# A change to a kernel

A Trainium2 kernel in raw Bass. Each change is traced through the code before it is run; then its result is given, and at the end why.

## The inputs

From the reference program:

~~~python
kernel_name = 'mk_gnn_ffn_d1_gnn_r8_1ee2d4'
~~~

The reference program's inputs, by name, type and shape:

~~~text
x: float32 [1250, 512]
src: int32 [41250]
dst: int32 [41250]
L0_gnn_wc: float32 [512, 512]
L0_gnn_wn: float32 [512, 512]
L0_gnn_bias: float32 [512]
L0_ffn_Wr: float32 [512, 8]
L0_ffn_br: float32 [8]
L0_ffn_W1: float32 [8, 512, 512]
L0_ffn_b1: float32 [8, 512]
L0_ffn_W2: float32 [8, 512, 512]
L0_ffn_b2: float32 [8, 512]
~~~

## The kernel

This version passes the check below. Parts that the changes do not touch are left out, as marked.

~~~python
import numpy as np
import concourse.bass as bass
from concourse import mybir
from contextlib import ExitStack
P = 128
H = 512
KC = H // P
N = 1250
E_EDGES = 41250
NEXP = 8
NT = -(-N // P)
LAST = N - (NT - 1) * P
NS = NT * P
ET = -(-E_EDGES // P)
TPC = 33
ETP = NT * TPC
GRP = 3
NG = TPC // GRP
SB = NT
MARGIN = 12
WIN = 28
WC = WIN * SB
QN = 32
QB = P // QN
QC = QN * SB
ROW = H + 2
TOKT = (N - NEXP) // P + NEXP
SLOTS = TOKT * P
PAD_SRC, PAD_DST = 16384, 8192
N_PAD_EDGES = ETP * P - E_EDGES
EPS = 1e-5
HB = NT // 2
TURN = 4
ROUNDS = -(-SB // TURN)
NPAY = 6
POOL_HOTS = 3
AHEAD = 4
ADJ_EXACT = 2048
ACT_TILES = [r for r in range(TPC) if (r + 1) * 20 // TPC > r * 20 // TPC]
ACT_TILES_0 = [r for r in range(TPC) if r % 8]
BASE = [P * r // TPC - MARGIN for r in range(TPC)]
def segments(r):
    out, d = [], BASE[r]
    while d < BASE[r] + WIN:
        c, q = d // P, d % P // QN
        end = min(BASE[r] + WIN, (d // QN + 1) * QN)
        out.append((c, q, (d - BASE[r]) * SB, (end - d) * SB, d % QN * SB))
        d = end
    return out
OPEN = {}
CLOSE = {}
for _r in range(TPC):
    for _c, _q, _, _, _ in segments(_r):
        OPEN.setdefault((_c, _q), _r)
        CLOSE[(_c, _q)] = _r
T_ID = 0
T_IOTA = T_ID + P
T_BASE = T_IOTA + WC // 2
T_EARLY = T_BASE + P
T_TRI = T_BASE + ETP
T_SMALL = T_TRI + P
T_PAD = T_SMALL + TOKT
T_PAY = T_PAD + NT
T_PLACE = T_PAY + NT * NPAY
T_DIFF = T_PLACE + NT * NEXP
T_TRI8 = T_DIFF + P
T_COLS = T_TRI8 + NEXP * NEXP
T_WIDE = HB * P
def tables():
    t = np.zeros((P, T_COLS + T_WIDE), np.float32)
    p = np.arange(P)
    t[:, T_ID:T_ID + P] = np.eye(P)
    t[:, T_TRI:T_TRI + P] = p[:, None] < p[None, :]
    t[:, T_IOTA:T_BASE] = np.arange(WC, dtype=np.float16).view(np.float32)
    t[:, T_SMALL:T_PAD] = np.arange(TOKT)
    t[:, T_BASE:T_BASE + ETP] = [SB * (P * i + b) for i in range(NT) for b in BASE]
    tok = P * np.arange(NT)[None, :] + p[:, None]
    t[:, T_PAD:T_PAD + NT] = tok >= N
    pay = np.zeros((P, NT, NPAY))
    pay[:, :, 0], pay[:, :, 1], pay[:, :, 2] = (tok - tok % P) * (tok < N), p[:, None] * (tok < N), tok < N
    t[:, T_PAY:T_PAY + NT * NPAY] = pay.reshape(P, -1)
    t[:, T_PLACE:T_DIFF] = (np.arange(NEXP) + NEXP - 1 + 8 * NEXP * (tok >= N)[:, :, None]).reshape(P, -1)
    d = np.eye(P) / 2 - np.eye(P, k=-1) / 2
    d[0, P - 1] = 0.5
    t[:, T_DIFF:T_DIFF + P] = d
    t[:, T_TRI8:T_COLS] = np.tril(np.ones((NEXP, NEXP)), -1).reshape(-1)
    t[:, T_COLS:] = np.arange(T_WIDE)
    return t
def wait_for(eng, sem, n):
    if not isinstance(n, int) or n > 0:
        eng.wait_ge(sem, n)
class Chain:
    def __init__(self, eng, sem, base=0):
        self.eng, self.sem, self.base, self.n = eng, sem, base, 0
    def link(self, ins):
        self.n += 1
        ins.then_inc(self.sem, 1)
        self.eng.wait_ge(self.sem, self.base + self.n)
def build(nc, x, src, dst, wc, wn, bias, Wr, br, W1, b1, W2, b2, tab, out):
    f32, bf16, f16, i32 = mybir.dt.float32, mybir.dt.bfloat16, mybir.dt.float16, mybir.dt.int32
    f32r = mybir.dt.float32r
    ALU, ACT, AX = mybir.AluOpType, mybir.ActivationFunctionType, mybir.AxisListType.X
    beta_rows = nc.dram_tensor("beta_rows", (NS, H), f32, kind="Internal").ap()
    node_rows = nc.dram_tensor("node_rows", (NS, ROW), f32, kind="Internal").ap()
    ctx = ExitStack()
    with ctx:
        def sb(name, shape, dt):
            return ctx.enter_context(nc.sbuf_tensor(name, shape, dt))
        def pb(name, shape, dt=f32):
            return ctx.enter_context(nc.psum_tensor(name, shape, dt))
        def sem(name):
            return ctx.enter_context(nc.semaphore(name))
        OH = P + WC
        with nc.sbuf_tensor("beta", [P, 2, NT, H], f32r) as beta:
            with nc.sbuf_tensor("ring", [P, TPC, OH], bf16) as ring:
                with nc.sbuf_tensor("lists", [P, 4 * ETP], f32) as lists:
# ... lines 117 to 121 left out
        with nc.sbuf_tensor("adj", [P, NT, NS], f16) as adj:
            with nc.sbuf_tensor("w_graph", [P, 2, KC, H], f32) as w_graph:
                pass
            with nc.sbuf_tensor("lhs", [P, 2, NT, P], f32r) as lhs:
# ... lines 126 to 137 left out
        X = xrow[:, :].rearrange("p (i c) -> p i c", i=NT)
# ... lines 139 to 158 left out
        onesb = sb("onesb", [P, P], bf16)
        onesf = sb("onesf", [P, P], f32)
        r0 = W1_LATE * KC * H
        raw = w1_sb[:, r0:r0 + 2 * 3 * P].bitcast(i32).rearrange("p (a c) -> p a c", a=2)
        rawf = w1_sb[:, r0 + 6 * P:r0 + 12 * P].rearrange("p (a c) -> p a c", a=2)
        lane_i = w1_sb[:, r0 + 12 * P:r0 + 15 * P].bitcast(i32)
        block_i = w1_sb[:, r0 + 16 * P:r0 + 19 * P].bitcast(i32)
# ... lines 166 to 190 left out
        def carve(n):
            used[0] += n
            assert used[0] <= NT * NS // 2 + 2 * KC * H
            return mid[:, used[0] - n:used[0]]
# ... lines 195 to 198 left out
        before = sb("before", [P, NEXP, NEXP], f32)
# ... lines 200 to 218 left out
        bankA = [pb(f"bankA{q}", [P, H]) for q in range(QB)]
# ... lines 220 to 235 left out
        S = {n: sem(n) for n in names}
# ... lines 237 to 240 left out
        def s(name):
            return S[name]
# ... lines 243 to 246 left out
        def _(sp):
            sp.dma_start(X[:, 0, 0:H], x[0:P, :]).then_inc(x_loaded[0], 16)
            def load_edges(c):
                for a, ids in enumerate((src, dst)):
                    sp.dma_start(raw[:, a, c * P:(c + 1) * P],
                                 ids[c * P * P:(c + 1) * P * P].rearrange("(t e) -> t e", e=P)).then_inc(edges_loaded[c], 16)
            def load_last_edges():
                full = (E_EDGES - 2 * P * P) // P
                at = (2 * P + full) * P
                sp.wait_ge(s("edge_pads_set"), 1)
                for a, ids in enumerate((src, dst)):
                    sp.dma_start(raw[0:full, a, 2 * P:3 * P],
                                 ids[2 * P * P:at].rearrange("(t e) -> t e", e=P)).then_inc(edges_loaded[2], 16)
                    sp.dma_start(raw[full:full + 1, a, 2 * P:2 * P + E_EDGES - at],
                                 ids[at:E_EDGES].rearrange("(t e) -> t e", t=1)).then_inc(edges_loaded[2], 16)
            load_edges(0)
            for c in range(KC):
# ... lines 264 to 277 left out
            def after_ring():
                for e in range(W1_LATE):
                    sp.dma_start(w1v[:, e], W1[e].rearrange("(k p) n -> p k n", p=P)).then_inc(s("w1_loaded"), 16)
                for e in range(W2_LATE, NEXP):
                    sp.dma_start(w2v[:, e], W2[e].rearrange("(k p) n -> p k n", p=P)).then_inc(s("w2_loaded"), 16)
            sp.wait_ge(s("flag_ready"), 1)
            slow = sp.value_load(flag_i[0:1, 0:1], min_val=0, max_val=1 << 30)
            def store_rows():
                with sp.Fori(0, NT) as i:
                    sp.wait_ge(s("x1_kept"), i + 1)
                    sp.wait_ge(s("rows_kept"), i + 1)
                    sp.dma_start(node_rows[bass.ds(i * P, P), :],
                                 X[:, bass.ds(i, 1), :].squeeze(1)).then_inc(s("rows_stored"), 16)
# ... lines 291 to 296 left out
                def store_beta(i):
                    sp.wait_ge(s("beta_whole"), i + 1)
                    sp.dma_start(beta_rows[bass.ds(i * P, P), :], whole_beta).then_inc(s("beta_stored"), 16)
# ... lines 300 to 305 left out
                if e == W2_LATE - 1:
                    sp.wait_ge(rows_got[AHEAD - 1], 16)
                sp.dma_start(w2v[:, e], W2[e].rearrange("(k p) n -> p k n", p=P)).then_inc(s("w2_loaded"), 16)
            sp.wait_ge(s("rows_stored"), 16 * NT)
            sp.dma_start(b2_b, b2.rearrange("e n -> (e n)").partition_broadcast(P)).then_inc(s("b2_loaded"), 16)
            sp.wait_ge(s("y_stored"), 16 * TOKT)
        @block.gpsimd
        def _(pool):
            pool.memset(eps[:, :], EPS).then_inc(s("consts_ready"), 1)
            pool.memset(raw[:, 0, 2 * P:3 * P], PAD_SRC)
            pool.memset(raw[:, 1, 2 * P:3 * P], PAD_DST).then_inc(s("edge_pads_set"), 1)
            pool.memset(onesb[:, :], 1.0)
            pool.memset(onesf[:, :], 1.0).then_inc(s("consts_ready"), 1)
            pool.wait_ge(s("wc_loaded"), 16)
            pool.dma_start(tabs[:, T_EARLY:T_COLS], tab[:, T_EARLY:T_COLS]).then_inc(s("more_tables"), 16)
            pool.dma_start(bias_b[:, :], bias.partition_broadcast(P)).then_inc(s("small_loaded"), 16)
            pool.dma_start(br_b[:, :], br.partition_broadcast(P)).then_inc(s("small_loaded"), 16)
            pool.dma_start(wr_sb[:, :, :], Wr.rearrange("(k p) n -> p k n", p=P)).then_inc(s("small_loaded"), 16)
            pool.dma_start(b1_rows[:, :], b1.rearrange("e (c p) -> (e c) p", p=P)).then_inc(s("small_loaded"), 16)
            def take_wait(took, col):
                pool.tensor_tensor(taker[:, col:col + 1], eps[:, :], eps[:, :], ALU.add).then_inc(took, 1)
            last_node, last_beta = pool.to_reg(N - 1), pool.to_reg(NS - 1)
            pool.wait_ge(s("small_loaded"), 64)
            with pool.Fori(0, NT) as i:
                pool.wait_ge(s("xn_ready"), i + 1)
                pool.tensor_tensor(X[:, bass.ds(i, 1), 0:H].squeeze(1), X[:, bass.ds(i, 1), 0:H].squeeze(1),
                                   bias_b[:, :], ALU.add).then_inc(s("bias_added"), 1)
            pool.wait_ge(s("flag_ready"), 1)
            slow = pool.value_load(flag_i[0:1, 0:1], min_val=0, max_val=1 << 30)
            with pool.If(slow == 0):
                pool.nop()
            with pool.Else():
                pool.wait_ge(s("beta_stored"), 16 * NT)
                pool.wait_ge(s("slow_lists"), 2)
                def gather(t, h):
                    wait_for(pool, s("edge_summed"), t + h * ETP)
                    pool.tensor_copy(gather_col[:, :], gather_at[:, bass.ds(t, 1)]).then_inc(s("col_ready"), 1)
                    wait_for(pool, s("took_slow"), t + h * ETP)
                    pool.wait_ge(s("col_ready"), t + (h * ETP + 1))
                    take_wait(s("took_slow"), 2)
                    pool.indirect_dma_start(got_row, None, beta_rows,
                                            bass.IndirectOffsetOnAxis(ap=gather_col[:, :], axis=0),
                                            bounds_check=last_beta, oob_is_err=False).then_inc(s("got_rows"), 16)
# ... lines 349 to 354 left out
            for i in range(POOL_HOTS):
                last = pool.tensor_scalar(lane_hot[:, i, :], iota16[:, 0:P], slot_lane_f[:, i:i + 1], None, ALU.is_equal)
            last.then_inc(s("lanes_ready"), 1)
            pool.wait_ge(s("rows_stored"), 16 * NT)
            pool.wait_ge(s("nodes_ready"), 1)
            for j in range(TOKT):
                pool.indirect_dma_start(rows[:, j, :], None, node_rows,
                                        bass.IndirectOffsetOnAxis(ap=node_i[:, j:j + 1], axis=0),
                                        bounds_check=last_beta, oob_is_err=False
                                        ).then_inc(rows_got[j] if j < AHEAD else s("later_rows"), 16)
            def store_result(j):
                wait_for(pool, s("took"), j)
                pool.wait_ge(s("y_ready"), j + 1)
                take_wait(s("took"), 1)
                pool.indirect_dma_start(out, bass.IndirectOffsetOnAxis(ap=row_at[:, :], axis=0), y_out, None,
                                        bounds_check=last_node, oob_is_err=False).then_inc(s("y_stored"), 16)
            store_result(0)
# ... lines 372 to 374 left out
        def _(act):
            def bank_evac(c, q):
                nc.scalar.activation(chunk[:, :, q * QN:(q + 1) * QN],
                                     bankA[q][:, 0:QC].rearrange("p (d s) -> p s d", s=SB), ACT.Copy,
                                     accum_out=bank_sums[:, bass.ds(c * QB + q, 1)]).then_inc(s("bank_out"), 1)
            def turned_evac(c, k):
                n = min(TURN, SB - k * TURN) * P
                act.wait_ge(s("turned"), c * ROUNDS + (k + 1))
                nc.scalar.copy(adj[:, bass.ds(c, 1), k * TURN * P:k * TURN * P + n].squeeze(1),
                               bankR[:, 0:n]).then_inc(s("turned_out"), 1)
            def widen(i, par, d0=0, d1=NT):
                nc.scalar.copy(lhs[:, par, d0:d1, :], adj[:, d0:d1, bass.ds(i * P, P)]).then_inc(s("lhs_ready"), 1)
            def stairs(i, g, first):
                if not first:
                    act.wait_ge(s("tiles_done"), i * NG + (g + 1 - NG))
                for r in range(g * GRP, (g + 1) * GRP):
                    if r in (ACT_TILES_0 if first else ACT_TILES):
                        last = nc.scalar.activation(ring[:, r, 0:P], iota16[:, 0:P], ACT.Sign, scale=-1.0,
                                                    bias=lane_half[:, bass.ds(i * TPC + r, 1)])
                last.then_inc(s("stairs_ready"), 1)
            def root(i):
                act.wait_ge(s("var_ready"), i + 1)
                nc.scalar.activation(std[:, :], mv[:, 1:2], ACT.Sqrt, bias=eps[:, 0:1]).then_inc(s("std_ready"), 1)
            def xT_copy(i):
                act.wait_ge(s("xT_turned"), i + 1)
                nc.scalar.copy(xT[:, :], bankT[:, :]).then_inc(s("xT_ready"), 1)
            act.dma_start(tabs[:, 0:T_EARLY], tab[:, 0:T_EARLY]).then_inc(s("tables_loaded"), 16)
            act.wait_ge(s("consts_ready"), 1)
            nc.scalar.activation(taker[:, 1:2], eps[:, 0:1], ACT.Sqrt)
            root(0)
            def lanes(c0, c1):
                act.wait_ge(s("edges_turned"), c1)
                nc.scalar.copy(lane_half[:, c0 * P:min(c1 * P, ETP)],
                               bankR[:, 0:min(c1 * P, ETP) - c0 * P]).then_inc(s("lanes_out"), 1)
            def body(i, first=False, final=False):
                def bank(q):
                    act.wait_ge(s("tiles_done"), i * NG + (CLOSE[(0, q)] // GRP + 1))
                    bank_evac(i, q)
                if first:
                    lanes(0, 1)
                    xT_copy(0)
                    act.wait_ge(s("lanes_out"), 1)
                    for g in range(4):
                        stairs(i, g, first)
                else:
                    if not final:
                        root(i + 1)
                    act.wait_ge(s("alpha_done"), i)
                    xT_copy(i)
                    act.wait_ge(s("tiles_done"), i * NG + (CLOSE[(-1, QB - 1)] // GRP + 1))
                    bank_evac(i - 1, QB - 1)
                    for g in range(2, 5):
                        stairs(i, g, first)
                    turned_evac(i - 1, 0)
                    stairs(i, 5, first)
                act.wait_ge(s("beta_done"), i + 1)
                nc.scalar.copy(beta[:, 0, bass.ds(i, 1), :].squeeze(1), bankB[:, :]).then_inc(s("beta_hi"), 1)
                if first:
                    lanes(1, 3)
                    stairs(i, 4, first)
                    stairs(i, 5, first)
                stairs(i, 6, first)
                if first:
                    root(1)
                if not first:
                    turned_evac(i - 1, 1)
                stairs(i, 7, first)
                stairs(i, 8, first)
                stairs(i, 9, first)
                stairs(i, 10, first)
                if not first:
                    turned_evac(i - 1, 2)
                if final:
                    act.wait_ge(s("alpha_done"), NT)
                    act.wait_ge(s("turned_out"), ROUNDS * (NT - 1))
                    widen(0, 0, 0, NT - 1)
                bank(0)
                bank(1)
                if first:
                    act.wait_ge(s("lanes_out"), 2)
                if not final:
                    stairs(i + 1, 0, False)
                    stairs(i + 1, 1, False)
                bank(2)
            body(0, True)
            with act.Fori(1, NT - 1) as i:
                body(i)
            body(NT - 1, final=True)
            act.wait_ge(s("tiles_done"), NT * NG)
            bank_evac(NT - 1, QB - 1)
            turned_evac(NT - 1, 0)
            act.wait_ge(s("turned_out"), ROUNDS * (NT - 1) + 1)
# ... lines 467 to 470 left out
            def second_norm(i):
                act.wait_ge(s("var2_ready"), i + 1)
                nc.scalar.activation(std2[:, :], mv2[:, 1:2], ACT.Sqrt, bias=eps[:, 0:1]).then_inc(s("std2_ready"), 1)
                nc.scalar.copy(X[:, bass.ds(i, 1), 0:H].squeeze(1), part[:, :]).then_inc(s("x1_kept"), 1)
                act.wait_ge(s("xn2_turned"), i + 1)
                wait_for(act, s("logits_done"), i)
                nc.scalar.copy(xT[:, :], bankT[:, :]).then_inc(s("xT2_ready"), 1)
            act.wait_ge(s("flag_ready"), 1)
            slow = act.value_load(flag_i[0:1, 0:1], min_val=0, max_val=1 << 30)
            with act.If(slow == 0):
                def block_out(i, par, final=False):
                    if not final:
                        act.wait_ge(s("sums_done"), i + 1)
                        widen(i + 2, par)
                    second_norm(i)
                block_out(0, 0)
                block_out(1, 1)
                with act.Fori(1, NT // 2 - 1) as m:
                    for par in range(2):
                        block_out(m * 2 + par, par)
                block_out(NT - 2, 0, final=True)
                block_out(NT - 1, 1, final=True)
            with act.Else():
                second_norm(0)
# ... lines 495 to 499 left out
            def xs_evac(j):
                act.wait_ge(s("xs_turned"), j + 1)
                nc.scalar.copy(xT[:, :], bankT[:, :]).then_inc(s("xs_out"), 1)
            def relu(j):
                act.wait_ge(s("h_turned"), j + 1)
                act.wait_ge(s("b1col_ready"), j + 1)
                for c in range(KC):
                    last = nc.scalar.activation(hidT[:, c * P:(c + 1) * P], bankC[:, c * P:(c + 1) * P], ACT.Relu,
                                                bias=b1_col[:, c:c + 1])
                last.then_inc(s("hT_ready"), 1)
# ... lines 510 to 515 left out
        def _(dve):
            V = nc.vector
            ch = Chain(dve, s("dve_pre"))
            V.memset(X[96:P, NT - 1, 0:H], 0.0).then_inc(s("pad_rows_zero"), 1)
            dve.wait_ge(x_loaded[0], 16)
            V.bn_stats(stats[:, :], X[:, 0, 0:H]).then_inc(s("stats_ready"), 1)
            dve.wait_ge(s("stats_ready"), 1)
            V.bn_aggr(mv[:, :], stats[:, :]).then_inc(s("var_ready"), 1)
            def edge_parts(c0, c1):
                for c in range(c0, c1):
                    dve.wait_ge(edges_loaded[c], 16 * (4 if c == 2 else 2))
                at = slice(c0 * P, c1 * P)
                V.tensor_scalar(lane_i[:, at], raw[:, 0, at], P - 1, None, ALU.bitwise_and)
                ch.link(V.tensor_scalar(block_i[:, at], raw[:, 0, at], 7, None, ALU.arith_shift_right))
                V.tensor_scalar(rawf[:, 0, at], lane_i[:, at], 0.5, None, ALU.add)
                V.scalar_tensor_tensor(rawf[:, 1, at], raw[:, 1, at], float(SB), block_i[:, at], ALU.mult,
                                       ALU.add).then_inc(s("edges_float"), 1)
            def keys(c0, c1):
                dve.wait_ge(s("edges_turned"), c1)
                end = min(c1 * P, ETP)
                if c0 == 0:
                    V.tensor_tensor(key[:, 0:P], bankC[:, 0:P], tabs[:, T_BASE:T_EARLY],
                                    ALU.subtract).then_inc(s("keys_out"), 1)
                else:
                    V.tensor_copy(key[:, P:ETP], bankC[:, 0:ETP - P]).then_inc(s("keys_out"), 1)
            def rest_of_tables():
                dve.wait_ge(s("more_tables"), 16)
                V.tensor_copy(trib[:, :], tabs[:, T_TRI:T_TRI + P])
                V.tensor_copy(pay[:, :, :], tabs[:, T_PAY:T_PAY + NT * NPAY].rearrange("p (i v) -> p i v", i=NT))
                V.tensor_copy(diff[:, :], tabs[:, T_DIFF:T_DIFF + P]).then_inc(s("casts_ready"), 1)
                V.tensor_tensor(key[:, P:ETP], key[:, P:ETP], tabs[:, T_EARLY:T_TRI],
                                ALU.subtract).then_inc(s("keys_out"), 1)
            edge_parts(0, 1)
            dve.wait_ge(s("std_ready"), 1)
            V.reciprocal(rstd[:, :], std[:, :]).then_inc(s("rstd_ready"), 1)
            dve.wait_ge(s("rstd_ready"), 1)
            V.tensor_scalar(xn[:, :], X[:, 0, 0:H], mv[:, 0:1], rstd[:, :], ALU.subtract,
                            ALU.mult).then_inc(s("xn_ready"), 1)
            dve.wait_ge(s("tables_loaded"), 16)
            keys(0, 1)
            dve.wait_ge(s("lanes_out"), 1)
            dve.wait_ge(s("keys_out"), 1)
            def add_alpha(i):
                dve.wait_ge(s("alpha_done"), i + 1)
                dve.wait_ge(s("bias_added"), i + 1)
                V.tensor_tensor(X[:, bass.ds(i, 1), 0:H].squeeze(1), X[:, bass.ds(i, 1), 0:H].squeeze(1),
                                bankC[:, :], ALU.add).then_inc(s("alpha_added"), 1)
            def body(i, first=False, second=False, final=False):
                on_act = ACT_TILES_0 if first else ACT_TILES
                late = 4 if first else 0
                if second:
                    dve.wait_ge(s("keys_out"), 2)
                    dve.wait_ge(s("lanes_out"), 2)
                for g in range(NG):
                    if not first:
                        dve.wait_ge(s("tiles_done"), i * NG + (g + 1 - NG))
                    if g == 1 + late and not final:
                        dve.wait_ge(s("stats_ready"), i + 2)
                        dve.wait_ge(s("xn_ready"), i + 1)
                    for r in range(g * GRP, (g + 1) * GRP):
                        if r not in on_act:
                            V.tensor_scalar(ring[:, r, 0:P], iota16[:, 0:P], lane_half[:, bass.ds(i * TPC + r, 1)], 0.5,
                                            ALU.is_le, ALU.subtract)
                        last = V.tensor_scalar(ring[:, r, P:OH], iota16[:, :], key[:, bass.ds(i * TPC + r, 1)],
                                               1.0 if r in on_act else 2.0, ALU.is_equal, ALU.mult)
                    last.then_inc(s("hot_ready"), 1)
                    if first and g == 3:
                        edge_parts(1, 3)
                    if first and g == 6:
                        keys(1, 3)
                    if second and g == 1:
                        rest_of_tables()
                    if g == late:
                        if first:
                            dve.wait_ge(x_loaded[1], 16)
                        if not final:
                            V.bn_stats(stats[:, :], X[:, bass.ds(i + 1, 1), 0:H].squeeze(1)).then_inc(s("stats_ready"), 1)
                    if g == 1 + late and not final:
                        V.bn_aggr(mv[:, :], stats[:, :]).then_inc(s("var_ready"), 1)
                    if g == 2 and not first:
                        add_alpha(i - 1)
                    if g == 3 + late and not final:
                        dve.wait_ge(s("std_ready"), i + 2)
                        V.reciprocal(rstd[:, :], std[:, :]).then_inc(s("rstd_ready"), 1)
                    if g == 4 + late and not final:
                        dve.wait_ge(s("rstd_ready"), i + 2)
                        dve.wait_ge(s("xT_turned"), i + 1)
                        V.tensor_scalar(xn[:, :], X[:, bass.ds(i + 1, 1), 0:H].squeeze(1), mv[:, 0:1], rstd[:, :],
                                        ALU.subtract, ALU.mult).then_inc(s("xn_ready"), 1)
                    if g == 7 and second:
                        dve.wait_ge(s("keys_out"), 3)
                        ch.link(V.tensor_scalar(missed, key, float(WC), None, ALU.is_ge))
                        ch.link(V.scalar_tensor_tensor(missed, key, 0.0, missed, ALU.is_lt, ALU.add))
                        V.tensor_reduce(checks[:, 0:1], missed, AX, ALU.add).then_inc(s("lists_checked"), 1)
                    if g == 9:
                        dve.wait_ge(s("beta_hi"), i + 1)
                        V.tensor_tensor(beta[:, 1, bass.ds(i, 1), :].squeeze(1), bankB[:, :],
                                        beta[:, 0, bass.ds(i, 1), :].squeeze(1), ALU.subtract).then_inc(s("beta_rest"), 1)
            body(0, first=True)
            dve.wait_ge(x_loaded[2], 16)
            body(1, second=True)
            for i in range(3, NT):
                dve.wait_ge(x_loaded[i], 16)
            with dve.Fori(2, NT - 1) as i:
                body(i)
            body(NT - 1, final=True)
            add_alpha(NT - 1)
            dve.wait_ge(s("bank_out"), NT * QB)
            ch.link(V.tensor_reduce(count[:, :], bank_sums[:, :], AX, ALU.max))
            V.tensor_scalar(checks[:, 1:2], count[:, :], float(ADJ_EXACT), None, ALU.is_ge).then_inc(s("sums_checked"), 1)
            dve.wait_ge(s("checks_summed"), 1)
            ch.link(V.tensor_reduce(flag_f[:, :], bankB[:, 0:2], AX, ALU.add))
            V.tensor_scalar(flag_i[:, :], flag_f[:, :], float(N_PAD_EDGES), None, ALU.subtract).then_inc(s("flag_ready"), 1)
            dve.wait_ge(s("b1_turned"), 1)
            V.tensor_copy(b1T[:, :], bankC[:, 0:NEXP * KC]).then_inc(s("b1_ready"), 1)
            def second_norm(i, ch):
                ch.link(V.bn_stats(stat2[:, :], part[:, :]))
                V.tensor_copy(taker[:, 0:1], stat2[:, 0:1])
                V.bn_aggr(mv2[:, 0:2], stat2[:, :]).then_inc(s("var2_ready"), 1)
                dve.wait_ge(s("std2_ready"), i + 1)
                ch.link(V.reciprocal(mv2[:, 1:2], std2[:, :]))
                wait_for(dve, s("xn2_turned"), i)
                V.tensor_scalar(xn[:, :], part[:, :], mv2[:, 0:1], mv2[:, 1:2], ALU.subtract, ALU.mult).then_inc(s("xn2_ready"), 1)
                V.tensor_copy(X[:, bass.ds(i, 1), H:H + 2].squeeze(1), mv2[:, :]).then_inc(s("rows_kept"), 1)
            dve.wait_ge(s("flag_ready"), 1)
            slow = dve.value_load(flag_i[0:1, 0:1], min_val=0, max_val=1 << 30)
            with dve.If(slow == 0):
                def graph_out(i, par):
                    c = Chain(dve, s("dve_fast"), i * 4)
                    Xi = X[:, bass.ds(i, 1), 0:H].squeeze(1)
                    dve.wait_ge(s("counts_done"), i + 1)
                    c.link(V.tensor_tensor(count[:, :], bankA[2 + par][:, 0:1], padding[:, bass.ds(i, 1)], ALU.add))
                    c.link(V.reciprocal(rcount[:, :], count[:, :]))
                    dve.wait_ge(s("sums_done"), i + 1)
                    wait_for(dve, s("x1_kept"), i)
                    V.scalar_tensor_tensor(part[:, :], bankA[par][:, :], rcount[:, 0:1], Xi, ALU.mult, ALU.add).then_inc(s("x1_ready"), 1)
                    dve.wait_ge(s("x1_ready"), i + 1)
                    second_norm(i, c)
                    assert c.n == 4
                graph_out(0, 0)
                graph_out(1, 1)
                with dve.Fori(1, NT // 2) as m:
                    for par in range(2):
                        graph_out(m * 2 + par, par)
            with dve.Else():
                dve.wait_ge(s("lhs_ready"), 3)
                def rejoin(i):
                    wait_for(dve, s("beta_stored"), i * 16)
                    V.tensor_tensor(whole_beta, beta[:, 0, bass.ds(i, 1), :].squeeze(1),
                                    beta[:, 1, bass.ds(i, 1), :].squeeze(1), ALU.add).then_inc(s("beta_whole"), 1)
# ... lines 666 to 675 left out
                c.link(V.tensor_tensor(block_f, block_f, src_rel, ALU.add))
                c.link(V.tensor_scalar(src_i, block_f, 0.5, None, ALU.subtract))
                V.tensor_scalar(gather_at, dst_f, float(NS - 1), None, ALU.min).then_inc(s("slow_lists"), 1)
                dve.wait_ge(s("wide_loaded"), 16)
                for h in range(2):
                    V.tensor_scalar(src_rel, src_i, float(h * T_WIDE), None, ALU.subtract).then_inc(s("slow_lists"), 1)
                    dve.wait_ge(s("slow_lists"), 2 + h)
                    def wide(t):
                        wait_for(dve, s("edge_summed"), t + h * ETP)
                        V.tensor_scalar(wide_hot, wide_iota, src_rel[:, bass.ds(t, 1)], None,
                                        ALU.is_equal).then_inc(s("wide_ready"), 1)
                    wide(0)
                    with dve.Fori(1, ETP) as t:
                        wide(t)
                    dve.wait_ge(s("edge_summed"), (h + 1) * ETP)
                    c = Chain(dve, s("dve_slow"), 2 * HB * h)
                    sums = [bankA[0], bankA[1], bankA[2], bankA[3], bankT]
                    for b in range(HB):
                        i = h * HB + b
                        c.link(V.tensor_tensor(count[:, :], bankB[:, b:b + 1], padding[:, i:i + 1], ALU.add))
                        c.link(V.reciprocal(rcount[:, :], count[:, :]))
                        V.scalar_tensor_tensor(X[:, i, 0:H], sums[b][:, :], rcount[:, 0:1], X[:, i, 0:H],
                                               ALU.mult, ALU.add).then_inc(s("slow_x1"), 1)
                dve.wait_ge(s("slow_x1"), NT)
                def block_norm(i):
                    wait_for(dve, s("x1_kept"), i)
                    wait_for(dve, s("xn2_ready"), i)
                    V.tensor_copy(part[:, :], X[:, bass.ds(i, 1), 0:H].squeeze(1)).then_inc(s("x1_ready"), 1)
                    dve.wait_ge(s("x1_ready"), i + 1)
                    second_norm(i, Chain(dve, s("dve_slow"), 4 * HB + i * 2))
                block_norm(0)
# ... lines 707 to 712 left out
            def over_exp(ap):
                return ap.unsqueeze(2).broadcast_to(full)
            def over_tiles(ap):
                return ap.unsqueeze(1).broadcast_to(full)
            logits = bankB[:, 0:NT * NEXP].rearrange("p (i e) -> p i e", e=NEXP)
            ch.link(V.tensor_tensor(logit[:, :, :], logits, over_tiles(br_b[:, :]), ALU.add))
# ... lines 719 to 729 left out
            ch.link(V.tensor_scalar(tiles_i[:, :], bankC[:, P:P + NEXP], P / 2 - 0.5, 1.0 / P, ALU.add, ALU.mult))
            ch.link(V.tensor_tensor(before[:, :, :], tri8, tiles_i[:, :].unsqueeze(1).broadcast_to([P, NEXP, NEXP]), ALU.mult))
            ch.link(V.tensor_reduce(first_slot[:, :], before[:, :, :], AX, ALU.add))
            ch.link(V.scalar_tensor_tensor(place[:, :, :], over_tiles(first_slot[:, :]), float(P),
# ... lines 734 to 746 left out
            def send(v):
                sh = [P, NT, NPAY // 2, TOKT]
                V.tensor_tensor(sent[:, :, v:v + NPAY // 2, :], tile_hot[:, :, :].unsqueeze(2).broadcast_to(sh),
                                pay[:, :, v:v + NPAY // 2].unsqueeze(3).broadcast_to(sh), ALU.mult).then_inc(s("sent_ready"), 1)
            send(0)
            dve.wait_ge(s("at_slots"), 1)
# ... lines 753 to 773 left out
            def xs_norm(j):
                wait_for(dve, s("xs_turned"), j)
                r = rows[:, bass.ds(j, 1), :].squeeze(1)
                V.tensor_scalar(xn[:, :], r[:, 0:H], r[:, H:H + 1], r[:, H + 1:H + 2], ALU.subtract,
                                ALU.mult).then_inc(s("xs_ready"), 1)
            def h_evac(j):
                dve.wait_ge(s("h_done"), j + 1)
                V.tensor_copy(hid, bankB[:, :]).then_inc(s("h_out"), 1)
                wait_for(dve, s("hT_ready"), j)
                V.tensor_copy(b1_col[:, :], b1_sel[:, bass.ds(j, 1), :].squeeze(1)).then_inc(s("b1col_ready"), 1)
            def add_b2(j):
                e = dve.value_load(exp_i[0:1, bass.ds(j, 1)], min_val=0, max_val=NEXP - 1)
                r = rows[:, bass.ds(j, 1), 0:H].squeeze(1)
                V.scalar_tensor_tensor(r, b2_b[:, bass.ds(e * H, H)], gate_s[:, bass.ds(j, 1)], r, ALU.mult,
                                       ALU.add).then_inc(s("b2_added"), 1)
            def result(j):
                dve.wait_ge(s("b2_added"), j + 1)
                dve.wait_ge(s("y_done"), j + 1)
                wait_for(dve, s("y_stored"), j * 16)
                r = rows[:, bass.ds(j, 1), :].squeeze(1)
                V.tensor_copy(row_at[:, :], out_i[:, bass.ds(j, 1)])
                V.scalar_tensor_tensor(y_out, bankA[0][:, :], gate_s[:, bass.ds(j, 1)], r[:, 0:H], ALU.mult,
                                       ALU.add).then_inc(s("y_ready"), 1)
            dve.wait_ge(rows_got[0], 16)
# ... lines 798 to 810 left out
            def step(j, first=False):
                xs_norm(j + 1)
                h_evac(j)
                if first:
                    dve.wait_ge(s("b2_loaded"), 16)
                add_b2(j - 1)
                result(j - 1)
# ... lines 818 to 822 left out
                step(j)
            h_evac(TOKT - 1)
            add_b2(TOKT - 2)
            add_b2(TOKT - 1)
            result(TOKT - 2)
            result(TOKT - 1)
        @block.tensor
        def _(pe):
            mm = nc.tensor.matmul
            def turn_edges(c0, c1):
                pe.wait_ge(s("edges_float"), 1 if c0 == 0 else 2)
                if c0:
                    pe.wait_ge(s("lanes_out"), 1)
                    pe.wait_ge(s("keys_out"), 1)
                for c in range(c0, c1):
                    nc.tensor.transpose(bankR[:, (c - c0) * P:(c - c0 + 1) * P], rawf[:, 0, c * P:(c + 1) * P], ident)
                    nc.tensor.transpose(bankC[:, (c - c0) * P:(c - c0 + 1) * P], rawf[:, 1, c * P:(c + 1) * P],
                                        ident).then_inc(s("edges_turned"), 1)
            def turn(c, k):
                pe.wait_ge(s("bank_out"), (c + 1) * QB)
                wait_for(pe, s("turned_out"), c * ROUNDS + k)
                for b in range(k * TURN, min((k + 1) * TURN, SB)):
                    at = (b - k * TURN) * P
                    last = mm(bankR[:, at:at + P], chunk[:, b, :], diff[:, :], start=True, stop=True)
                last.then_inc(s("turned"), 1)
            def tiles(i, g, first, final):
                pe.wait_ge(s("hot_ready"), i * NG + (g + 1))
                pe.wait_ge(s("stairs_ready"), i * NG + (g + 1))
                for r in range(g * GRP, (g + 1) * GRP):
                    for c, q, k0, n, col in segments(r):
                        if (c < 0 and first) or (c > 0 and final):
                            continue
                        start = OPEN[(c, q)] == r and c >= 0 and not (c == 0 and (1, q) in OPEN and not first)
                        if start:
                            if c == 1:
                                pe.wait_ge(s("bank_out"), i * QB + (q + 1))
                            elif not first:
                                pe.wait_ge(s("bank_out"), i * QB + (q + 1 - QB))
                        last = mm(bankA[q][:, col:col + n], ring[:, r, 0:P], ring[:, r, P + k0:P + k0 + n],
                                  start=start, stop=True, skip_group_check=True)
                last.then_inc(s("tiles_done"), 1)
            def body(i, first=False, second=False, final=False):
                if first:
                    pe.wait_ge(s("tables_loaded"), 16)
                    pe.wait_ge(s("consts_ready"), 2)
                    turn_edges(0, 1)
                pe.wait_ge(s("xn_ready"), i + 1)
                for c in range(KC):
                    last = nc.tensor.transpose(bankT[:, c * P:(c + 1) * P], xn[:, c * P:(c + 1) * P], ident)
                last.then_inc(s("xT_turned"), 1)
                tiles(i, 0, first, final)
                if not first:
                    tiles(i, 1, first, final)
                pe.wait_ge(s("xT_ready"), i + 1)
                if not first:
                    pe.wait_ge(s("beta_rest"), i)
                for c in range(KC):
                    if first:
                        pe.wait_ge(wn_loaded[c], 16)
                    last = mm(bankB[:, :], xT[:, c * P:(c + 1) * P], wn_sb[:, c, :], start=c == 0, stop=c == KC - 1)
                last.then_inc(s("beta_done"), 1)
                if not first:
                    if second:
                        pe.wait_ge(s("casts_ready"), 1)
                        pe.wait_ge(s("lanes_out"), 2)
                    turn(i - 1, 0)
                    tiles(i, 2, first, final)
                    tiles(i, 3, first, final)
                    tiles(i, 4, first, final)
                    turn(i - 1, 1)
                    pe.wait_ge(s("alpha_added"), i)
                else:
                    turn_edges(1, 3)
                    for g in range(1, 7):
                        tiles(i, g, first, final)
                    pe.wait_ge(s("wc_loaded"), 16)
                    pe.wait_ge(s("keys_out"), 2)
                for c in range(KC):
                    last = mm(bankC[:, :], xT[:, c * P:(c + 1) * P], wc_sb[:, c, :], start=c == 0, stop=c == KC - 1)
                last.then_inc(s("alpha_done"), 1)
                if not first:
                    turn(i - 1, 2)
                for g in range(7 if first else 5, NG):
                    tiles(i, g, first, final)
            body(0, first=True)
            body(1, second=True)
            with pe.Fori(2, NT - 1) as i:
                body(i)
            body(NT - 1, final=True)
            pe.wait_ge(s("alpha_added"), NT)
            pe.wait_ge(s("small_loaded"), 64)
            nc.tensor.transpose(bankC[:, 0:NEXP * KC], b1_rows[:, :], ident[0:NEXP * KC, 0:NEXP * KC]).then_inc(s("b1_turned"), 1)
            def partial(d, par=0):
                for a in range(2):
                    last = mm(bankA[par][:, :], lhs[:, par, d, :], beta[:, a, d, :], start=d == 0 and a == 0,
                              stop=True, skip_group_check=True)
                return last
            pe.wait_ge(s("lhs_ready"), 1)
            pe.wait_ge(s("bank_out"), NT * QB - QB + 1)
            partial(0)
            partial(1)
# ... lines 924 to 928 left out
            pe.wait_ge(s("beta_rest"), NT)
            mm(bankB[:, 0:2], onesf[:, :], checks[:, :], start=True, stop=True).then_inc(s("checks_summed"), 1)
            partial(5)
            partial(6)
# ... lines 933 to 936 left out
            def second_turn(i):
                pe.wait_ge(s("xn2_ready"), i + 1)
                for c in range(KC):
                    last = nc.tensor.transpose(bankT[:, c * P:(c + 1) * P], xn[:, c * P:(c + 1) * P], ident)
                last.then_inc(s("xn2_turned"), 1)
            def router(i):
                pe.wait_ge(s("xT2_ready"), i + 1)
                for c in range(KC):
                    last = mm(bankB[:, bass.ds(i * NEXP, NEXP)], xT[:, c * P:(c + 1) * P], wr_sb[:, c, :],
                              start=c == 0, stop=c == KC - 1)
                last.then_inc(s("logits_done"), 1)
# ... lines 948 to 950 left out
            with pe.If(slow == 0):
                def sums(i, par, first=False):
                    for d in range(NT):
                        last = mm(bankA[2 + par][:, 0:1], adj[:, d, bass.ds(i * P, P)], onesb[:, 0:1], start=d == 0,
                                  stop=d == NT - 1, skip_group_check=True)
                    last.then_inc(s("counts_done"), 1)
# ... lines 957 to 974 left out
                def edge(t, first=False):
                    pe.wait_ge(s("got_rows"), (t + 1) * 16)
                    pe.wait_ge(s("wide_ready"), t + 1)
                    for b in range(HB):
                        hot_b = wide_hot[:, b * P:(b + 1) * P]
                        mm(acc[b][:, :], hot_b, got_row, start=first, stop=True, skip_group_check=True)
                        last = mm(bankB[:, b:b + 1], hot_b, onesf[:, 0:1], start=first and b == 0, stop=True,
                                  skip_group_check=True)
                    last.then_inc(s("edge_summed"), 1)
# ... lines 984 to 996 left out
            W = NT * NEXP
# ... lines 998 to 1005 left out
            pe.wait_ge(s("lanes_ready"), 1)
            def to_slots(v, at, n):
                for i in range(NT):
                    last = mm(at, lane_hot[:, i, :], sent[:, i, v:v + n, :].rearrange("p v j -> p (v j)"),
                              start=i == 0 and v > 0, stop=True, skip_group_check=True)
                return last
# ... lines 1012 to 1014 left out
            def xs_turn(j):
                pe.wait_ge(s("xs_ready"), j + 1)
                for c in range(KC):
                    last = nc.tensor.transpose(bankT[:, c * P:(c + 1) * P], xn[:, c * P:(c + 1) * P], ident)
                last.then_inc(s("xs_turned"), 1)
            def expert_of(j):
                return pe.value_load(exp_i[0:1, bass.ds(j, 1)], min_val=0, max_val=NEXP - 1)
            def up(j):
                e = expert_of(j)
                pe.wait_ge(s("xs_out"), j + 1)
                for c in range(KC):
                    last = mm(bankB[:, :], xT[:, c * P:(c + 1) * P], w1_sb[:, bass.ds(e * (KC * H) + c * H, H)],
                              start=c == 0, stop=c == KC - 1)
                last.then_inc(s("h_done"), 1)
            def down(j):
                e = expert_of(j)
                pe.wait_ge(s("hT_ready"), j + 1)
                wait_for(pe, s("y_ready"), j)
                for c in range(KC):
                    last = mm(bankA[0][:, :], hidT[:, c * P:(c + 1) * P], w2_sb[:, bass.ds(e * (KC * H) + c * H, H)],
                              start=c == 0, stop=c == KC - 1)
                last.then_inc(s("y_done"), 1)
            def h_turn(j):
                pe.wait_ge(s("h_out"), j + 1)
                for c in range(KC):
                    last = nc.tensor.transpose(bankC[:, c * P:(c + 1) * P], hid[:, c * P:(c + 1) * P], ident)
                last.then_inc(s("h_turned"), 1)
# ... lines 1042 to 1063 left out
_INS = ['x', 'src', 'dst', 'L0_gnn_wc', 'L0_gnn_wn', 'L0_gnn_bias', 'L0_ffn_Wr', 'L0_ffn_br', 'L0_ffn_W1', 'L0_ffn_b1',
        'L0_ffn_W2', 'L0_ffn_b2']
def kernel(**inputs):
# ... lines 1067 to 1070 left out
    for name in _INS:
        a = np.ascontiguousarray(inputs[name])
        arrays[f"in_{name}"] = a
        args.append(nc.dram_tensor(f"in_{name}", a.shape, mybir.dt.from_np(a.dtype), kind="ExternalInput").ap())
    t = tables()
    arrays["tables"] = t
    args.append(nc.dram_tensor("tables", t.shape, mybir.dt.float32, kind="ExternalInput").ap())
    args.append(nc.dram_tensor("result", (N, H), mybir.dt.float32, kind="ExternalOutput").ap())
# ... lines 1079 to 1082 left out
~~~

## The check

Each version is built for the chip and then run in the instruction-level simulator with its race detector on. The run must end, and the outputs must be finite and agree with the reference within bounds. A version can fail by a data race, a semaphore race, a deadlock, NaN or inf, wrong values, a read of memory that it has not written, or a refusal by the build. The simulator fills memory that was never written with NaN and refuses most reads of bytes that still belong to an earlier tile.

## Change 1, to the kernel above

~~~diff
--- before.py
+++ after.py
@@ -92,10 +92,14 @@
 class Chain:
     def __init__(self, eng, sem, base=0):
         self.eng, self.sem, self.base, self.n = eng, sem, base, 0
-    def link(self, ins):
+    def mark(self, ins):
         self.n += 1
         ins.then_inc(self.sem, 1)
-        self.eng.wait_ge(self.sem, self.base + self.n)
+        return self.n
+    def need(self, n):
+        self.eng.wait_ge(self.sem, self.base + n)
+    def link(self, ins):
+        self.need(self.mark(ins))
 def build(nc, x, src, dst, wc, wn, bias, Wr, br, W1, b1, W2, b2, tab, out):
     f32, bf16, f16, i32 = mybir.dt.float32, mybir.dt.bfloat16, mybir.dt.float16, mybir.dt.int32
     f32r = mybir.dt.float32r
@@ -312,9 +316,9 @@
         @block.gpsimd
         def _(pool):
             pool.memset(eps[:, :], EPS).then_inc(s("consts_ready"), 1)
+            pool.memset(onesb[:, :], 1.0).then_inc(s("consts_ready"), 1)
             pool.memset(raw[:, 0, 2 * P:3 * P], PAD_SRC)
             pool.memset(raw[:, 1, 2 * P:3 * P], PAD_DST).then_inc(s("edge_pads_set"), 1)
-            pool.memset(onesb[:, :], 1.0)
             pool.memset(onesf[:, :], 1.0).then_inc(s("consts_ready"), 1)
             pool.wait_ge(s("wc_loaded"), 16)
             pool.dma_start(tabs[:, T_EARLY:T_COLS], tab[:, T_EARLY:T_COLS]).then_inc(s("more_tables"), 16)
@@ -326,8 +330,8 @@
                 pool.tensor_tensor(taker[:, col:col + 1], eps[:, :], eps[:, :], ALU.add).then_inc(took, 1)
             last_node, last_beta = pool.to_reg(N - 1), pool.to_reg(NS - 1)
             pool.wait_ge(s("small_loaded"), 64)
+            pool.wait_ge(s("alpha_added"), NT)
             with pool.Fori(0, NT) as i:
-                pool.wait_ge(s("xn_ready"), i + 1)
                 pool.tensor_tensor(X[:, bass.ds(i, 1), 0:H].squeeze(1), X[:, bass.ds(i, 1), 0:H].squeeze(1),
                                    bias_b[:, :], ALU.add).then_inc(s("bias_added"), 1)
             pool.wait_ge(s("flag_ready"), 1)
@@ -411,16 +415,17 @@
                     act.wait_ge(s("tiles_done"), i * NG + (CLOSE[(0, q)] // GRP + 1))
                     bank_evac(i, q)
                 if first:
+                    xT_copy(0)
                     lanes(0, 1)
-                    xT_copy(0)
                     act.wait_ge(s("lanes_out"), 1)
-                    for g in range(4):
+                    for g in range(7):
                         stairs(i, g, first)
+                    root(1)
                 else:
+                    act.wait_ge(s("alpha_done"), i)
+                    xT_copy(i)
                     if not final:
                         root(i + 1)
-                    act.wait_ge(s("alpha_done"), i)
-                    xT_copy(i)
                     act.wait_ge(s("tiles_done"), i * NG + (CLOSE[(-1, QB - 1)] // GRP + 1))
                     bank_evac(i - 1, QB - 1)
                     for g in range(2, 5):
@@ -431,11 +436,8 @@
                 nc.scalar.copy(beta[:, 0, bass.ds(i, 1), :].squeeze(1), bankB[:, :]).then_inc(s("beta_hi"), 1)
                 if first:
                     lanes(1, 3)
-                    stairs(i, 4, first)
-                    stairs(i, 5, first)
-                stairs(i, 6, first)
-                if first:
-                    root(1)
+                else:
+                    stairs(i, 6, first)
                 if not first:
                     turned_evac(i - 1, 1)
                 stairs(i, 7, first)
@@ -526,7 +528,10 @@
                     dve.wait_ge(edges_loaded[c], 16 * (4 if c == 2 else 2))
                 at = slice(c0 * P, c1 * P)
                 V.tensor_scalar(lane_i[:, at], raw[:, 0, at], P - 1, None, ALU.bitwise_and)
-                ch.link(V.tensor_scalar(block_i[:, at], raw[:, 0, at], 7, None, ALU.arith_shift_right))
+                return ch.mark(V.tensor_scalar(block_i[:, at], raw[:, 0, at], 7, None, ALU.arith_shift_right))
+            def edge_floats(c0, c1, parts):
+                ch.need(parts)
+                at = slice(c0 * P, c1 * P)
                 V.tensor_scalar(rawf[:, 0, at], lane_i[:, at], 0.5, None, ALU.add)
                 V.scalar_tensor_tensor(rawf[:, 1, at], raw[:, 1, at], float(SB), block_i[:, at], ALU.mult,
                                        ALU.add).then_inc(s("edges_float"), 1)
@@ -545,19 +550,19 @@
                 V.tensor_copy(diff[:, :], tabs[:, T_DIFF:T_DIFF + P]).then_inc(s("casts_ready"), 1)
                 V.tensor_tensor(key[:, P:ETP], key[:, P:ETP], tabs[:, T_EARLY:T_TRI],
                                 ALU.subtract).then_inc(s("keys_out"), 1)
-            edge_parts(0, 1)
+            parts = edge_parts(0, 1)
             dve.wait_ge(s("std_ready"), 1)
             V.reciprocal(rstd[:, :], std[:, :]).then_inc(s("rstd_ready"), 1)
             dve.wait_ge(s("rstd_ready"), 1)
             V.tensor_scalar(xn[:, :], X[:, 0, 0:H], mv[:, 0:1], rstd[:, :], ALU.subtract,
                             ALU.mult).then_inc(s("xn_ready"), 1)
+            edge_floats(0, 1, parts)
             dve.wait_ge(s("tables_loaded"), 16)
             keys(0, 1)
             dve.wait_ge(s("lanes_out"), 1)
             dve.wait_ge(s("keys_out"), 1)
             def add_alpha(i):
                 dve.wait_ge(s("alpha_done"), i + 1)
-                dve.wait_ge(s("bias_added"), i + 1)
                 V.tensor_tensor(X[:, bass.ds(i, 1), 0:H].squeeze(1), X[:, bass.ds(i, 1), 0:H].squeeze(1),
                                 bankC[:, :], ALU.add).then_inc(s("alpha_added"), 1)
             def body(i, first=False, second=False, final=False):
@@ -580,10 +585,10 @@
                                                1.0 if r in on_act else 2.0, ALU.is_equal, ALU.mult)
                     last.then_inc(s("hot_ready"), 1)
                     if first and g == 3:
-                        edge_parts(1, 3)
-                    if first and g == 6:
+                        edge_floats(1, 3, edge_parts(1, 3))
+                    if first and g == 9:
                         keys(1, 3)
-                    if second and g == 1:
+                    if second and g == 5:
                         rest_of_tables()
                     if g == late:
                         if first:
@@ -648,6 +653,7 @@
                     c.link(V.reciprocal(rcount[:, :], count[:, :]))
                     dve.wait_ge(s("sums_done"), i + 1)
                     wait_for(dve, s("x1_kept"), i)
+                    dve.wait_ge(s("bias_added"), i + 1)
                     V.scalar_tensor_tensor(part[:, :], bankA[par][:, :], rcount[:, 0:1], Xi, ALU.mult, ALU.add).then_inc(s("x1_ready"), 1)
                     dve.wait_ge(s("x1_ready"), i + 1)
                     second_norm(i, c)
@@ -694,6 +700,7 @@
                         i = h * HB + b
                         c.link(V.tensor_tensor(count[:, :], bankB[:, b:b + 1], padding[:, i:i + 1], ALU.add))
                         c.link(V.reciprocal(rcount[:, :], count[:, :]))
+                        dve.wait_ge(s("bias_added"), i + 1)
                         V.scalar_tensor_tensor(X[:, i, 0:H], sums[b][:, :], rcount[:, 0:1], X[:, i, 0:H],
                                                ALU.mult, ALU.add).then_inc(s("slow_x1"), 1)
                 dve.wait_ge(s("slow_x1"), NT)
@@ -829,6 +836,10 @@
         @block.tensor
         def _(pe):
             mm = nc.tensor.matmul
+            def warm(n):
+                for _ in range(n):
+                    mm(bankA[QB - 1][:, :], onesb[:, :], onesb[:, :].unsqueeze(1).broadcast_to([P, H // P, P]),
+                       start=True, stop=True)
             def turn_edges(c0, c1):
                 pe.wait_ge(s("edges_float"), 1 if c0 == 0 else 2)
                 if c0:
@@ -863,15 +874,18 @@
                 last.then_inc(s("tiles_done"), 1)
             def body(i, first=False, second=False, final=False):
                 if first:
+                    pe.wait_ge(s("consts_ready"), 2)
+                    warm(12)
                     pe.wait_ge(s("tables_loaded"), 16)
-                    pe.wait_ge(s("consts_ready"), 2)
-                    turn_edges(0, 1)
                 pe.wait_ge(s("xn_ready"), i + 1)
                 for c in range(KC):
                     last = nc.tensor.transpose(bankT[:, c * P:(c + 1) * P], xn[:, c * P:(c + 1) * P], ident)
                 last.then_inc(s("xT_turned"), 1)
-                tiles(i, 0, first, final)
-                if not first:
+                if first:
+                    turn_edges(0, 1)
+                    warm(2)
+                else:
+                    tiles(i, 0, first, final)
                     tiles(i, 1, first, final)
                 pe.wait_ge(s("xT_ready"), i + 1)
                 if not first:
@@ -893,7 +907,7 @@
                     pe.wait_ge(s("alpha_added"), i)
                 else:
                     turn_edges(1, 3)
-                    for g in range(1, 7):
+                    for g in range(7):
                         tiles(i, g, first, final)
                     pe.wait_ge(s("wc_loaded"), 16)
                     pe.wait_ge(s("keys_out"), 2)
@@ -911,6 +925,7 @@
             body(NT - 1, final=True)
             pe.wait_ge(s("alpha_added"), NT)
             pe.wait_ge(s("small_loaded"), 64)
+            pe.wait_ge(s("consts_ready"), 3)
             nc.tensor.transpose(bankC[:, 0:NEXP * KC], b1_rows[:, :], ident[0:NEXP * KC, 0:NEXP * KC]).then_inc(s("b1_turned"), 1)
             def partial(d, par=0):
                 for a in range(2):
~~~

### Trace

1. The hunks in order.
   - `Chain`: `link` is split into `mark` and `need`; semaphore `dve_pre`.
   - Pool: the `onesb` memset moves up and gains a `consts_ready` increment.
   - Pool bias loop: waits once for `alpha_added` ≥ NT and drops its `xn_ready` wait; `X`, `bias_added`.
   - ACT `body`, first trip: `xT_copy(0)` precedes `lanes(0, 1)`, stairs 0..6 run early, `root(1)` precedes the beta copy.
   - ACT, other trips: `root(i + 1)` follows `xT_copy(i)`.
   - DVE: `edge_parts` is split off from `edge_floats`; `keys(1, 3)` moves g 6 → 9; `rest_of_tables` moves g 1 → 5; `add_alpha` drops `bias_added`; `graph_out` and the slow sums gain it.
   - PE: `warm` on `bankA[3]`; `turn_edges(0, 1)` after the x transposes; tiles 0..6 after `turn_edges(1, 3)`; `consts_ready` ≥ 3 before the b1 transpose.

2. `consts_ready`. Pool now increments at eps (1), onesb (2), onesf (3), all from one engine, with `edge_pads_set` still after both raw memsets. ACT waits for 1 and needs eps. PE waits for 2 and then reads `onesb`, whose own memset gives the second increment. Is `onesf` read under the old threshold? Its first printed read is `mm(bankB[:, 0:2], onesf...)`, after the new wait for 3. Closed.

3. `warm` operands. Stationary `onesb` is [128,128] bf16. Moving is [128,4,128] with a zero step, 512 columns. The output `bankA[3][:, :]` is 512 fp32, which the Trainium skill gives as exactly one 2 KiB bank. Dim 0 still carries the partitions. The 2-D output against the 3-D moving operand has equal element counts. Legal by what is printed.

4. Does `warm` pollute the tile sums with 128s? Quarter 3 of chunk 0 opens where BASE + 28 > 96: r = 21 has BASE 81 − 12 = 69, end 97. In body 0, `start` is true there (c == 0, first); (−1,3) is skipped. That `first_mm` clears the whole bank's written bits, so its own columns and later columns are overwritten before accumulating. The writes are all on PE, whose matmuls complete in program order. The first ACT read is `bank_evac(0, 3)` in body 1, after `tiles_done` ≥ 11 + 2. All 320 columns have been written by then. The warm values disappear.

5. DVE chain. `edge_parts(0, 1)` marks n = 1; `need(1)` follows xn. `edge_parts(1, 3)` marks 2 and `need(2)` is immediate. No link falls between. The marked instruction is the later of the two writers, on a strictly FIFO queue, so the wait still stands between both integer writes and the float reads. `lane_i` and `block_i` are not overwritten meanwhile.

6. Start-up deadlock? DVE gives `var_ready` 1; ACT `root(0)` gives `std_ready` 1; DVE gives `xn_ready` 1, then `edges_float` 1. PE: consts 2, tables, xn 1, transposes, `xT_turned` 1, then `turn_edges` meets `edges_float` 1 and gives `edges_turned` 1. ACT copies xT, then lanes; DVE does keys. PE's `xT_ready` 1 needs only the ACT copy. No cycle.

7. Body 0 onward. ACT runs stairs 0..6 (columns 0..20 of `lane_half`, inside the first 128), then `root(1)` needs `var_ready` 2. DVE reaches that at g = 5, after `edges_loaded` and `x_loaded[1]`, with no PE tile wait because `first` skips `tiles_done`. DVE g = 7 needs `std_ready` 2, already given by that root; g = 8 needs `xT_turned` 1. PE meanwhile does beta, then `turn_edges(1, 3)` on `edges_float` 2 (DVE g = 3), `lanes_out` 1, `keys_out` 1. DVE at g = 9 runs `keys(1, 3)` on `edges_turned` 3, then waits for `beta_hi` 1, which ACT gives before `lanes(1, 3)`. PE does tiles 0..6 and waits for `keys_out` 2, so bankC is not overwritten by alpha before it is read. Stairs 7..10 follow on ACT. Counts: 7 + 4 = 11 stairs, as before.

8. Body i ≥ 1. Could `root(i + 1)` behind `alpha_done` ≥ i and `xT_turned` ≥ i + 1 stall DVE g = 3? Take i = 2: alpha_done 2 is PE body 1; xT_turned 3 needs xn_ready 3, produced in DVE body 1 at g = 4, and the end of PE body 1, fed by DVE body 1 and ACT stairs already issued. `var_ready` 4 comes at DVE body 2 g = 1. Then `std_ready` 4 releases g = 3. PE tiles(2,0) and (2,1) need stairs given in ACT body 1. For i = 8, xT_turned 9 and alpha_done 8 follow the same way; the final trip, i = 9, skips root. `std` is rewritten only after the `var_ready` that DVE issues after its previous reciprocal. No cycle and no overwrite race.

9. `rest_of_tables` at g = 5 of body 1. PE stands at `casts_ready` before `turn(0, 0)` with only groups 0 and 1 of body 1 done. Does DVE need more? Its g = 5 wait is `tiles_done` ≥ 11 + 6 − 11 = 6, all from body 0; `add_alpha(0)` needs alpha_done 1; std_ready 3 and xT_turned 2 are available, since PE transposes before stopping. It proceeds. Body 1 uses key columns 33..65 and body 2 uses 66..98; corrected columns ≥ 128 are first used in body 3. `keys_out` 3 is awaited at g = 7 before the check. `key[:, P:ETP]` was written at body 0 g = 9 and `keys_out` 2 opens body 1.

10. Bias on X. The removed pool wait `xn_ready` guarded the pool's write against norm reads. Now `alpha_added` 10 (NT = 10) is issued after every DVE `bn_stats`, xn and `add_alpha`, and alpha itself depends on each xn. Loading of X is covered transitively by `x_loaded` on DVE. The removed `bias_added` in `add_alpha` prevented two concurrent read-modify-writes; the single pool wait now separates them entirely. Next readers: `graph_out` waits `bias_added` ≥ i + 1 before `part = ... + Xi`; slow sums do likewise. ACT's rewrite of X follows `var2_ready`, hence that read. SP stores follow `x1_kept` and `rows_kept`.

11. Can pool's wait block anyone? `alpha_added` 10 needs nothing from pool beyond DMAs issued earlier. The flag needs bank sums and lists, no bias. DVE waits for bias only after flag_ready, and pool has no intervening wait there. Closed. Where `bias_b` lies is in omitted lines; its read now comes later, beside W1/W2 loads. No printed line places it under those, so it stays an unseen risk only.

12. Nothing printed fails. The riskiest new access is pool's late write of X beside DVE's read of the same block, closed by `dve.wait_ge(s("bias_added"), i + 1)` together with `pool.wait_ge(s("alpha_added"), NT)`. Next is `warm` on `bankA[3]`, closed by the opening `start=True` at r = 21. The forecast is a pass, with residual doubt over unseen storage of `bias_b` and the builder's view of the broadcast operand.

Verdict before the run: it passes the check (chance of passing: 85 in 100).

### Result

The version passed the check. It also gave the right result on a Trainium2 chip.

## Why change 1 passed

A near version failed with a data race:

~~~text
RaceCondition: Single-core race (core 0)
READ(onesf) without proper synchronization with prior op WRITE(onesf) which is Pool instruction #9, but this READ is only synchronized with Pool instructions through #8.
Prior Instruction I-191 :  PL Memset out=[dt.float32@onesf_set:[[128, 128], [1, 128]]] mode=Const constant=1065353216  update:S[consts_ready]++1
Current Instruction I-2739 :  PE Matmult wait:S[beta_rest]>=10 out=[dt.float32@bankB_set:[[512, 128], [1, 2]]] in=[dt.float32@checks_set:[[2, 128], [1, 2]], dt.float32@onesf_set:[[128, 128], [1, 128]]] start_tensor_calc=True stop_tensor_calc=True tile_size=(128, 128) tile_position=(0, 0)  update:S[checks_summed]++1
~~~

From that version to this one:

~~~diff
--- before.py
+++ after.py
@@ -926,4 +926,5 @@
             pe.wait_ge(s("alpha_added"), NT)
             pe.wait_ge(s("small_loaded"), 64)
+            pe.wait_ge(s("consts_ready"), 3)
             nc.tensor.transpose(bankC[:, 0:NEXP * KC], b1_rows[:, :], ident[0:NEXP * KC, 0:NEXP * KC]).then_inc(s("b1_turned"), 1)
             def partial(d, par=0):
~~~

The easiest place to break was the meaning of `consts_ready`. Before the change its second increment came from the `onesf` memset, so PE's opening `pe.wait_ge(s("consts_ready"), 2)` covered `onesf`. Now `pool.memset(onesb[:, :], 1.0).then_inc(s("consts_ready"), 1)` gives the second increment and `onesf` gives the third, so the same wait vouches only for eps and `onesb`, which `warm` reads.

The line that keeps it right is `pe.wait_ge(s("consts_ready"), 3)` before the b1 transpose; `mm(bankB[:, 0:2], onesf[:, :], checks[:, :]...)` comes later on PE. The near version differs by that line alone. Its message names that pair: the Pool Memset of `onesf` (I-191, updating `consts_ready`) and the PE Matmult I-2739 into `bankB`, ordered with Pool only through #8. The write is #9; #8 is likely the `PAD_DST` memset, reached through `edge_pads_set`, the edge loads, DVE and `edges_float`. `small_loaded` ≥ 64, raised by DMAs that Pool issues after the memset, was not counted as ordering it.

The rule, a threshold must reach the increment of the write being read or of a later compute instruction of its engine, unless the read is ordered after the write in another way, comes from the code and the message. The other moved dependency, X against bias, is held by `pool.wait_ge(s("alpha_added"), NT)` and `bias_added` ≥ i + 1.

The trace in hindsight. The forecast was right. Step 2 decided it: it counted eps 1, onesb 2, onesf 3, asked whether `onesf` is read under the old threshold, and closed it with the wait for 3, the line the near version lacks. One sentence is too narrow: step 11 says that `alpha_added` 10 needs nothing from Pool beyond DMAs issued earlier, but it also needs Pool's memsets of eps, `onesb` and the edge pads, through `consts_ready` and `edge_pads_set`. They too come before Pool's wait, so its conclusion stands. Recounted: r = 21 starts at 69 and ends at 97; 11 + 2 = 13 precedes the first evacuation of quarter 3; the DVE wait in body 1 at g = 5 is 6; body 3 is the first to use key columns from 128 on (99 to 131).

Step 12 ranked the X write first, while the near run points at `onesf`. Step 11 left the storage of `bias_b` open and step 12 the broadcast operand; the pass settles both for the simulator, and the chip gave the right result.

To carry over. When an increment is inserted ahead of others on a shared counting semaphore, recount every wait on it: an unchanged threshold may now stop short of a later write that it used to cover, so each reader of that later buffer needs the new count, unless it is ordered after the write in another way.
